# A change to a kernel

A Trainium2 kernel in raw Bass. Each change is traced through the code before it is run; then its result is given, and at the end why.

## The kernel

This version passes the check below.

~~~python
import concourse.bass as bass
from concourse import mybir
from contextlib import ExitStack
def dlrm_tower(nc, ids, picked_ids, dense, tables, w1_pairs, w1_dense, b1, w2, b2, w3, out):
    fp32 = mybir.dt.float32
    fp32r = mybir.dt.float32r
    int32 = mybir.dt.int32
    ALU = mybir.AluOpType
    ACT = mybir.ActivationFunctionType
    P = 128
    BATCH = out.shape[1]
    TILES = BATCH // P
    D = dense.shape[1]
    NT = len(tables)
    NF = NT + 1
    QUAD = 4
    NS = picked_ids.shape[0]
    TS = TILES - picked_ids.shape[1] // P
    picked_tables = tables[NT - NS:]
    TROWS = 125
    CHUNKS = [tbl.shape[0] // TROWS for tbl in picked_tables]
    KMAX = max(CHUNKS)
    MADE = [n - 1 for n in CHUNKS]
    SLOTS = 12
    LOADS = 3
    PARTS = 3
    SHIFTS = NF // 2
    PITCH = NF + SHIFTS
    KI = 9
    KP = NF // KI
    H1, H2 = w1_dense.shape[1], w2.shape[1]
    M1, M2 = H1 // P, H2 // P
    BLK = 32
    QUADRANTS = P // BLK
    def quads(t):
        n = NF if t < TS else NF - NS
        return [range(f, min(f + QUAD, n)) for f in range(0, n, QUAD)]
    STEPS = {
        (0, "start"): [("select", 0)],
        (0, 1): [("select", 1)],
        (0, 2): [("select", 2)],
        (0, 3): [("select", 3)],
        (0, 4): [("select", 4)],
        (0, 5): [("select", 5)],
        (0, 6): [("select", 6)],
        (0, "gram"): [("select", 7), ("pairs", 0), ("dense", 0)],
        (1, 0): [("layer1", 0), ("select", 8)],
        (1, 4): [("layer2", 0)],
        (2, 0): [("layer3", 0)],
        (2, 1): [("pairs", 1), ("dense", 1)],
        (2, 2): [("layer1", 1)],
        (2, 4): [("layer2", 1)],
        (3, 0): [("layer3", 1)],
        (3, 1): [("pairs", 2), ("dense", 2)],
        (3, 2): [("layer1", 2)],
        (3, 3): [("layer2", 2)],
        (3, "gram"): [("dense", 3), ("warm", 7), ("pairs", 3), ("layer3", 2), ("layer1", 3), ("layer2", 3), ("layer3", 3)],
    }
    def steps_after(t, q):
        return STEPS.get((t, q), [])
    RING = 3
    turn = {}
    for t, q in [(0, "start")] + [(t, q) for t in range(TILES) for q in [*range(len(quads(t))), "mid", "gram"]]:
        if q in range(len(quads(t))):
            turn["quad", t, q] = len(turn)
        for step in steps_after(t, q):
            if step[0] in ("select", "layer3"):
                turn[step] = len(turn)
    ctx = ExitStack()
    with ctx:
        def sb(name, shape, dt=fp32):
            return ctx.enter_context(nc.sbuf_tensor(name, shape, dt))
        def ps(name, shape):
            return ctx.enter_context(nc.psum_tensor(name, shape, fp32))
        def sem(name):
            return ctx.enter_context(nc.semaphore(name))
        ids_sb = sb("ids_sb", [P, TILES, NT], mybir.dt.int32)
        dense_sb = sb("dense_sb", [P, TILES, D])
        emb = [sb(f"emb{t}", [P, quads(t)[-1][-1], D]) for t in range(TILES)]
        identity = sb("identity", [P, P])
        feat_t = sb("feat_t", [P, TILES, P * NF + BLK - NF])
        feat_v = feat_t[:, :, 0:P * NF].rearrange("p t (b f) -> p t b f", f=NF)
        pairs = sb("pairs", [P, BLK * PITCH])
        packed = sb("packed", [P, 2, NF * SHIFTS])
        pairs_t = sb("pairs_t", [KI * SHIFTS, KP, P])
        h1_t = sb("h1_t", [P, M1, P])
        h2_t = sb("h2_t", [P, TILES, M2, P])
        ids_all = sb("ids_all", [P, LOADS, (TILES - TS) * P], int32)
        row_int = [sb(f"row_int{k}", [TROWS, k], int32) for k in sorted(set(CHUNKS))]
        row_of = {k: sb(f"row_of{k}", [TROWS, k]) for k in sorted(set(CHUNKS))}
        table_raw = sb("table_raw", [TROWS, LOADS, KMAX * D])
        table_hi = sb("table_hi", [TROWS, PARTS, KMAX * D], fp32r)
        table_lo = sb("table_lo", [TROWS, PARTS, KMAX * D], fp32r)
        distance = sb("distance", [TROWS, 2, (TILES - TS) * P])
        last_hot = sb("last_hot", [TROWS, 2, (TILES - TS) * P], fp32r)
        one_hot = sb("one_hot", [TROWS, SLOTS, (TILES - TS) * P], fp32r)
        y_row = sb("y_row", [1, BATCH])
        w1p_sb = sb("w1p_sb", [KI * SHIFTS, KP, H1])
        w1d_sb = sb("w1d_sb", [P, H1])
        w2_sb = sb("w2_sb", [P, M1, H2])
        w3_sb = sb("w3_sb", [P, M2])
        b1_sb = sb("b1_sb", [P, M1])
        b2_sb = sb("b2_sb", [P, M2])
        ring = [ps(f"ring{i}", [P, QUAD, P]) for i in range(RING)]
        gram_ps = ps("gram_ps", [P, BLK, BLK])
        pairs_t_ps = ps("pairs_t_ps", [P, QUAD, P])
        mlp_ps = [ps(f"mlp_ps{i}", [P, QUAD, P]) for i in range(2)]
        h1_ps = [mlp_ps[m % 2][:, m // 2, :] for m in range(M1)]
        h2_ps = [mlp_ps[0][:, M1 // 2, :], pairs_t_ps[:, KP, :]]
        ids_in = sem("ids_in")
        dense_in = sem("dense_in")
        weights_in = sem("weights_in")
        identity_zero = sem("identity_zero")
        identity_ready = sem("identity_ready")
        tail_zero = sem("tail_zero")
        gathered = [[sem(f"gathered_{t}_{q}") for q in range(len(quads(t)))] for t in range(TILES)]
        ring_filled = sem("ring_filled")
        ring_copied = sem("ring_copied")
        rows_numbered = sem("rows_numbered")
        row_of_ready = sem("row_of_ready")
        ids_all_in = [sem(f"ids_all_in{i}") for i in range(LOADS)]
        table_in = [sem(f"table_in{i}") for i in range(LOADS)]
        hi_ready = sem("hi_ready")
        lo_ready = sem("lo_ready")
        one_hot_ready = sem("one_hot_ready")
        one_hot_used = sem("one_hot_used")
        ids_all_used = sem("ids_all_used")
        distance_ready = sem("distance_ready")
        last_hot_ready = sem("last_hot_ready")
        gram_ready = sem("gram_ready")
        pairs_ready = sem("pairs_ready")
        packed_ready = sem("packed_ready")
        pairs_transposed = sem("pairs_transposed")
        pairs_t_ready = sem("pairs_t_ready")
        h1_summed = sem("h1_summed")
        h1_ready = [sem("h1_ready_dve"), sem("h1_ready_act")]
        h2_summed = sem("h2_summed")
        h2_ready = [sem("h2_ready_dve"), sem("h2_ready_act")]
        y_out = sem("y_out")
        block = ctx.enter_context(nc.Block())
        @block.sync
        def _(sp):
            sp.dma_start(ids_sb[:], ids).then_inc(ids_in, 16)
            def load_table(s):
                if s >= LOADS:
                    sp.wait_ge(ids_all_used, s - LOADS + 1)
                    sp.wait_ge(last_hot_ready, s - LOADS + 1)
                sp.dma_start(ids_all[:, s % LOADS, :],
                             picked_ids[s:s + 1, :].to_broadcast([P, picked_ids.shape[1]])).then_inc(
                                 ids_all_in[s % LOADS], 16)
                n = CHUNKS[s]
                rows = picked_tables[s].rearrange("(p k) d -> p (k d)", k=n)
                for a, b in ((0, 112), (112, TROWS)):
                    sp.dma_start(table_raw[a:b, s % LOADS, 0:n * D], rows[a:b, :]).then_inc(
                        table_in[s % LOADS], 16)
            load_table(0)
            sp.dma_start(dense_sb[:], dense.rearrange("(t p) d -> p t d", p=P)).then_inc(dense_in, 16)
            for s in range(1, NS):
                load_table(s)
                if s == LOADS + 2:
                    for dst, src in ((w1p_sb[:], w1_pairs), (w1d_sb[:], w1_dense),
                                     (w2_sb[:], w2.rearrange("(k p) n -> p k n", p=P)),
                                     (b1_sb[:], b1), (b2_sb[:], b2), (w3_sb[:], w3)):
                        sp.dma_start(dst, src).then_inc(weights_in, 16)
            sp.wait_ge(ring_copied, len(turn))
            sp.dma_start(out, y_row[:]).then_inc(y_out, 16)
            sp.wait_ge(y_out, 16)
        @block.gpsimd
        def _(pool):
            nc.gpsimd.memset(feat_t[:, :, P * NF:], 0.0).then_inc(tail_zero, 1)
            nc.gpsimd.memset(identity[:], 0.0).then_inc(identity_zero, 1)
            for rows in row_int:
                nc.gpsimd.iota(rows[:], pattern=[[1, rows.shape[1]]], base=0,
                               channel_multiplier=rows.shape[1]).then_inc(rows_numbered, 1)
            pool.wait_ge(identity_zero, 1)
            nc.gpsimd.affine_select(out=identity[:], in_=identity[:], compare_op=ALU.not_equal, fill=1.0,
                                    base=0, pattern=[[-1, P]], channel_multiplier=1).then_inc(identity_ready, 1)
            pool.wait_ge(ids_in, 16)
            for t in range(TILES):
                for q, features in enumerate(quads(t)):
                    for f in features:
                        if f > 0:
                            pool.indirect_dma_start(
                                emb[t][:, f - 1, :], None, tables[f - 1],
                                bass.IndirectOffsetOnAxis(ap=ids_sb[:, t, f - 1:f], axis=0),
                            ).then_inc(gathered[t][q], 16)
        @block.vector
        def _(dve):
            def make_one_hot(s):
                n, before = CHUNKS[s], sum(MADE[:s])
                dve.wait_ge(ids_all_in[s % LOADS], 16 * (s // LOADS + 1))
                for k in range(MADE[s]):
                    if k == (n - 2 if s == 0 else 2):
                        dve.wait_ge(hi_ready, s + 1)
                        nc.vector.tensor_tensor(table_lo[:, s % PARTS, 0:n * D], table_raw[:, s % LOADS, 0:n * D],
                                                table_hi[:, s % PARTS, 0:n * D].bitcast(fp32),
                                                ALU.subtract).then_inc(lo_ready, 1)
                    c = before + k
                    if c >= SLOTS:
                        dve.wait_ge(one_hot_used, c - SLOTS + 1)
                    last = nc.vector.tensor_scalar(one_hot[:, c % SLOTS, :], ids_all[0:TROWS, s % LOADS, :],
                                                   row_of[n][:, k:k + 1], None, ALU.is_equal)
                    last.then_inc(one_hot_ready, 1)
                dve.wait_ge(one_hot_ready, before + MADE[s])
                dve.wait_ge(lo_ready, s + 1)
                dve.sem_inc(ids_all_used, 1)
            def layer1(t):
                if t == 0:
                    dve.wait_ge(weights_in, 96)
                dve.wait_ge(h1_summed, 2 * t + 1)
                for m in range(0, M1, 2):
                    nc.vector.tensor_scalar(h1_t[:, m, :], h1_ps[m], b1_sb[:, m:m + 1], 0.0,
                                            ALU.add, ALU.max).then_inc(h1_ready[0], 1)
            def layer2(t):
                dve.wait_ge(h2_summed, M2 * t + 1)
                nc.vector.tensor_scalar(h2_t[:, t, 0, :], h2_ps[0], b2_sb[:, 0:1], 0.0,
                                        ALU.add, ALU.max).then_inc(h2_ready[0], 1)
            def take_steps(t, q):
                for step, i in steps_after(t, q):
                    if step == "select" and i + 1 < NS:
                        make_one_hot(i + 1)
                    if step == "layer1":
                        layer1(i)
                    if step == "layer2":
                        layer2(i)
            dve.wait_ge(rows_numbered, len(row_int))
            for rows in row_int:
                last = nc.vector.tensor_copy(row_of[rows.shape[1]][:], rows[:])
                last.then_inc(row_of_ready, 1)
            dve.wait_ge(row_of_ready, len(row_int))
            make_one_hot(0)
            take_steps(0, "start")
            for t in range(TILES):
                for q in range(len(quads(t))):
                    take_steps(t, q)
                take_steps(t, "mid")
                dve.wait_ge(gram_ready, t + 1)
                if t >= 1:
                    dve.wait_ge(packed_ready, t)
                by_j = gram_ps[:].rearrange("p g j -> p j g")
                to_j = pairs[:].rearrange("p (i j) -> p j i", j=PITCH)
                nc.vector.transpose(to_j[:, 1:NF, :], by_j[:, 1:NF, :])
                nc.vector.transpose(to_j[:, NF:PITCH, :], by_j[:, 0:SHIFTS, :]).then_inc(pairs_ready, 1)
                dve.wait_ge(pairs_ready, t + 1)
                if t >= 2:
                    dve.wait_ge(pairs_transposed, t - 1)
                rows = pairs[:, 1:1 + NF * (PITCH + 1)].rearrange("p (i s) -> p i s", i=NF)
                nc.vector.tensor_copy(packed[:, t % 2, :].rearrange("p (i s) -> p i s", i=NF),
                                      rows[:, :, 0:SHIFTS]).then_inc(packed_ready, 1)
                take_steps(t, "gram")
        @block.scalar
        def _(act):
            def round_table(s):
                act.wait_ge(table_in[s % LOADS], 32 * (s // LOADS + 1))
                if s >= PARTS:
                    act.wait_ge(ring_filled, turn["select", s - PARTS] + 1)
                nc.scalar.copy(table_hi[:, s % PARTS, 0:CHUNKS[s] * D],
                               table_raw[:, s % LOADS, 0:CHUNKS[s] * D]).then_inc(hi_ready, 1)
            def make_last_hot(s):
                k = CHUNKS[s] - 1
                act.wait_ge(ids_all_in[s % LOADS], 16 * (s // LOADS + 1))
                if s >= 2:
                    act.wait_ge(last_hot_ready, s - 1)
                nc.scalar.activation(distance[:, s % 2, :], ids_all[0:TROWS, s % LOADS, :], ACT.Square,
                                     bias=row_of[CHUNKS[s]][:, k:k + 1], scale=-1.0).then_inc(distance_ready, 1)
                act.wait_ge(distance_ready, s + 1)
                nc.scalar.activation(last_hot[:, s % 2, :], distance[:, s % 2, :], ACT.Relu,
                                     bias=1.0, scale=-1.0).then_inc(last_hot_ready, 1)
            def copy_selected(s):
                n = turn["select", s]
                act.wait_ge(ring_filled, n + 1)
                nc.scalar.copy(feat_v[:, TS:TILES, :, NF - NS + s],
                               ring[n % RING][:, 0:TILES - TS, :]).then_inc(ring_copied, 1)
            def copy_pairs(t):
                act.wait_ge(pairs_transposed, t + 1)
                nc.scalar.copy(pairs_t[:], pairs_t_ps[0:KI * SHIFTS, 0:KP, :]).then_inc(pairs_t_ready, 1)
            def layer1(t):
                if t == 0:
                    act.wait_ge(weights_in, 96)
                act.wait_ge(h1_summed, 2 * t + 2)
                for m in range(1, M1, 2):
                    nc.scalar.activation(h1_t[:, m, :], h1_ps[m], ACT.Relu,
                                         bias=b1_sb[:, m:m + 1]).then_inc(h1_ready[1], 1)
            def layer2(t):
                act.wait_ge(h2_summed, M2 * t + 2)
                nc.scalar.activation(h2_t[:, t, 1, :], h2_ps[1], ACT.Relu,
                                     bias=b2_sb[:, 1:2]).then_inc(h2_ready[1], 1)
            def layer3(t):
                n = turn["layer3", t]
                act.wait_ge(ring_filled, n + 1)
                nc.scalar.copy(y_row[:, t * P:(t + 1) * P], ring[n % RING][0:1, 0, :]).then_inc(ring_copied, 1)
            def take_steps(t, q):
                for step, i in steps_after(t, q):
                    if step == "select":
                        if i + 1 < NS:
                            make_last_hot(i + 1)
                        copy_selected(i)
                        if i + PARTS < NS:
                            round_table(i + PARTS)
                    if step == "pairs":
                        copy_pairs(i)
                    if step == "layer1":
                        layer1(i)
                    if step == "layer2":
                        layer2(i)
                    if step == "layer3":
                        layer3(i)
            act.wait_ge(row_of_ready, len(row_int))
            make_last_hot(0)
            for s in range(min(PARTS, NS)):
                round_table(s)
            take_steps(0, "start")
            for t in range(TILES):
                for q, features in enumerate(quads(t)):
                    n = turn["quad", t, q]
                    act.wait_ge(ring_filled, n + 1)
                    nc.scalar.copy(feat_v[:, t, :, features[0]:features[-1] + 1].rearrange("p b f -> p f b"),
                                   ring[n % RING][:, 0:len(features), :]).then_inc(ring_copied, 1)
                    take_steps(t, q)
                take_steps(t, "mid")
                take_steps(t, "gram")
        @block.tensor
        def _(pe):
            def ring_free(n):
                if n >= RING:
                    pe.wait_ge(ring_copied, n - RING + 1)
            def select(s):
                n, before = turn["select", s], sum(MADE[:s])
                ring_free(n)
                for k in range(CHUNKS[s]):
                    c = before + k
                    if k < MADE[s]:
                        pe.wait_ge(one_hot_ready, c + 1)
                        rows = one_hot[:, c % SLOTS, :]
                    else:
                        pe.wait_ge(last_hot_ready, s + 1)
                        rows = last_hot[:, s % 2, :]
                    if k == 0:
                        pe.wait_ge(hi_ready, s + 1)
                        pe.wait_ge(lo_ready, s + 1)
                    for part in (table_hi, table_lo):
                        last = nc.tensor.matmul(ring[n % RING][:, 0:TILES - TS, :],
                                                part[:, s % PARTS, k * D:(k + 1) * D], rows,
                                                start=(k == 0 and part is table_hi),
                                                stop=(k == CHUNKS[s] - 1 and part is table_lo))
                    last.then_inc(one_hot_used if k < MADE[s] else ring_filled, 1)
            def layer1_sum(m, weights, inputs, first=False, last=False):
                return nc.tensor.matmul(h1_ps[m], weights[:, m * P:(m + 1) * P], inputs,
                                        start=first and m < 2, stop=last, skip_group_check=True)
            BY_BANK = [*range(0, M1, 2), *range(1, M1, 2)]
            def transpose_pairs(t):
                pe.wait_ge(packed_ready, t + 1)
                if t >= 1:
                    pe.wait_ge(h2_ready[1], t)
                for k in range(KP):
                    last = nc.tensor.transpose(pairs_t_ps[0:KI * SHIFTS, k, :],
                                               packed[:, t % 2, KI * SHIFTS * k:KI * SHIFTS * (k + 1)],
                                               identity[:])
                last.then_inc(pairs_transposed, 1)
            def dense_part(t):
                if t == 0:
                    pe.wait_ge(weights_in, 96)
                for m in BY_BANK:
                    if t >= 1 and m < 2:
                        pe.wait_ge([h2_ready[0], h1_ready[1]][m], [t, (M1 // 2) * t][m])
                    layer1_sum(m, w1d_sb, feat_v[:, t, :, 0], first=True)
            def layer1(t):
                pe.wait_ge(pairs_t_ready, t + 1)
                for m in BY_BANK:
                    for k in range(KP):
                        last = layer1_sum(m, w1p_sb[:, k, :], pairs_t[:, k, :], last=(k == KP - 1))
                    if m >= M1 - 2:
                        last.then_inc(h1_summed, 1)
            def layer2(t):
                for half in range(2):
                    for m in range(M2):
                        for k in range(half, M1, 2):
                            if m == 0:
                                pe.wait_ge(h1_ready[half], (M1 // 2) * t + k // 2 + 1)
                            if m == 0 and k == 0:
                                pe.wait_ge(h1_ready[0], (M1 // 2) * (t + 1))
                            last = nc.tensor.matmul(h2_ps[m], w2_sb[:, k, m * P:(m + 1) * P], h1_t[:, k, :],
                                                    start=(k == 0), stop=(k == M1 - 1))
                        if half == 1:
                            last.then_inc(h2_summed, 1)
            def layer3(t):
                n = turn["layer3", t]
                ring_free(n)
                for k in range(M2):
                    pe.wait_ge(h2_ready[k], t + 1)
                    last = nc.tensor.matmul(ring[n % RING][0:1, 0, :], w3_sb[:, k:k + 1], h2_t[:, t, k, :],
                                            start=(k == 0), stop=(k == M2 - 1))
                last.then_inc(ring_filled, 1)
            def warm(count):
                n = turn["layer3", TILES - 2]
                ring_free(n)
                for _ in range(count):
                    nc.tensor.matmul(ring[n % RING][:, 0, :], identity[:], identity[:], start=True, stop=True)
            def take_steps(t, q):
                for step, i in steps_after(t, q):
                    {"select": select, "pairs": transpose_pairs, "dense": dense_part, "layer1": layer1,
                     "layer2": layer2, "layer3": layer3, "warm": warm}[step](i)
            take_steps(0, "start")
            pe.wait_ge(identity_ready, 1)
            pe.wait_ge(dense_in, 16)
            pe.wait_ge(tail_zero, 1)
            for t in range(TILES):
                for q, features in enumerate(quads(t)):
                    n = turn["quad", t, q]
                    pe.wait_ge(gathered[t][q], 16 * sum(1 for f in features if f > 0))
                    ring_free(n)
                    for k, f in enumerate(features):
                        rows = emb[t][:, f - 1, :] if f > 0 else dense_sb[:, t, :]
                        last = nc.tensor.transpose(ring[n % RING][:, k, :], rows, identity[:])
                    last.then_inc(ring_filled, 1)
                    take_steps(t, q)
                gathered_last = turn["quad", t, len(quads(t)) - 1]
                pe.wait_ge(ring_copied, 1 + (gathered_last if t < TS else max(gathered_last, turn.get(("select", NS - 1), 0))))
                if t >= 1:
                    pe.wait_ge(pairs_ready, t)
                for g in range(BLK):
                    if g == BLK // 2:
                        take_steps(t, "mid")
                    for c in range(QUADRANTS):
                        at = (BLK * c + g) * NF
                        last = nc.tensor.matmul(gram_ps[BLK * c:BLK * (c + 1), g, 0:NF],
                                                feat_t[:, t, at:at + BLK], feat_t[:, t, at:at + NF],
                                                start=True, stop=True)
                last.then_inc(gram_ready, 1)
                take_steps(t, "gram")
_TABLES = 26
_FEATURES = _TABLES + 1
_P = 128
_SELECTED = (6, 7, 9, 14, 16, 17, 18, 1, 5)
_SELECTED_FROM = 1
_ORDER = tuple(f for f in range(_TABLES) if f not in _SELECTED) + _SELECTED
def _pair_rows():
    import numpy as _np
    row = {}
    for a in range(_FEATURES):
        for b in range(a + 1, _FEATURES):
            row[a, b] = len(row)
    feature = (0,) + tuple(f + 1 for f in _ORDER)
    rows = []
    for i in range(_FEATURES):
        for s in range(1, _FEATURES // 2 + 1):
            rows.append(row[tuple(sorted((feature[i], feature[(i + s) % _FEATURES])))])
    return _np.array(rows)
def kernel(**inputs):
    import numpy as _np
    import concourse.bacc as _bacc
    from concourse import mybir as _mybir
    from concourse.bass_utils import run_bass_kernel_spmd as _run
    ids = _np.asarray(inputs["ids"])[:, list(_ORDER)]
    w1 = _np.asarray(inputs["W_top1"])
    batch = ids.shape[0]
    rows = _pair_rows()
    laid_out = {
        "ids": ids.reshape(batch // _P, _P, _TABLES).transpose(1, 0, 2),
        "picked_ids": ids[_SELECTED_FROM * _P:, _TABLES - len(_SELECTED):].T,
        "dense": _np.asarray(inputs["r_dense_features"]),
        "w1_pairs": w1[rows].reshape(3, len(rows) // 3, -1).transpose(1, 0, 2),
        "w1_dense": w1[len(rows):],
        "b1": _np.asarray(inputs["b_top1"]).reshape(-1, _P).T,
        "w2": _np.asarray(inputs["W_top2"]),
        "b2": _np.asarray(inputs["b_top2"]).reshape(-1, _P).T,
        "w3": _np.asarray(inputs["W_top3"]).reshape(-1, _P).T,
    }
    for f in range(_TABLES):
        laid_out[f"tbl_{f}"] = _np.asarray(inputs[f"tbl_{f}"])
    nc = _bacc.Bacc("TRN2", target_bir_lowering=False, num_devices=1)
    arrays, aps = {}, {}
    for name, a in laid_out.items():
        a = _np.ascontiguousarray(a)
        arrays[f"in_{name}_dram"] = a
        aps[name] = nc.dram_tensor(f"in_{name}_dram", a.shape, _mybir.dt.from_np(a.dtype),
                                   kind="ExternalInput").ap()
    out = nc.dram_tensor("out_dram", (1, batch), _mybir.dt.float32, kind="ExternalOutput").ap()
    dlrm_tower(nc, aps["ids"], aps["picked_ids"], aps["dense"], [aps[f"tbl_{f}"] for f in _ORDER],
               aps["w1_pairs"], aps["w1_dense"], aps["b1"], aps["w2"], aps["b2"], aps["w3"], out)
    r = _run(nc, [arrays], core_ids=[0])
    return r.results[0]["out_dram"].reshape(batch, 1)
~~~

## The check

Each version is built for the chip and then run in the instruction-level simulator with its race detector on. The run must end, and the outputs must be finite and agree with the reference within bounds. A version can fail by a data race, a semaphore race, a deadlock, NaN or inf, wrong values, a read of memory that it has not written, or a refusal by the build. The simulator fills memory that was never written with NaN and refuses most reads of bytes that still belong to an earlier tile.

## Change 1, to the kernel above

~~~diff
--- before.py
+++ after.py
@@ -53,8 +53,8 @@
         (3, 0): [("layer3", 1)],
         (3, 1): [("pairs", 2), ("dense", 2)],
         (3, 2): [("layer1", 2)],
-        (3, 3): [("layer2", 2)],
-        (3, "gram"): [("dense", 3), ("warm", 7), ("pairs", 3), ("layer3", 2), ("layer1", 3), ("layer2", 3), ("layer3", 3)],
+        (3, 3): [("dense", 3)],
+        (3, "gram"): [("layer2", 2), ("warm", 3), ("pairs", 3), ("layer3", 2), ("layer1", 3), ("layer2", 3), ("layer3", 3)],
     }
     def steps_after(t, q):
         return STEPS.get((t, q), [])
~~~

### Trace

1. The single hunk edits `STEPS`. Key `(3, 3)` changes from `("layer2", 2)` to `("dense", 3)`. Key `(3, "gram")` loses its leading `("dense", 3)`, gains a leading `("layer2", 2)`, and `warm` drops from 7 to 3. This touches the PE order of writes to `h1_ps` and `h2_ps` (banks `mlp_ps[0]`, `mlp_ps[1]`, `pairs_t_ps`), the places of `layer2(2)` on DVE and ACT, and the semaphores `h2_ready`, `h1_ready`, `h2_summed`. No shape or buffer changes.

2. Are the keys reached? `kernel` slices `picked_ids` from row 128, so `TS` = 1 whatever the batch; the keys name tiles 0 to 3, so TILES is 4. `_SELECTED` has 9 entries: NS = 9, NF = 27. For t = 3, `n = NF - NS` = 18, giving quads 0-3, 4-7, 8-11, 12-15, 16-17, so q runs 0 to 4. Key `(3, 3)` is reached on every engine.

3. Does `turn` move? It counts quads, `select` and `layer3` only. Neither `dense` nor `layer2` takes a turn, and `layer3(2)` stays in `(3, "gram")` ahead of `layer3(3)`. Ring numbering and the final `sp.wait_ge(ring_copied, len(turn))` are unchanged.

4. Does the shorter `warm` matter? `warm(3)` writes `ring[n % RING][:, 0, :]` with n = `turn["layer3", 2]`, after `ring_free(n)`. The later `layer3(2)` starts its own group with `start=(k == 0)` in the same bank on the same queue. Nothing counts warm matmuls, so three instead of seven changes no semaphore value.

5. PE program order for t = 3 is now: quad 0, `layer3(1)`; quad 1, `transpose_pairs(2)`, `dense_part(2)`; quad 2, `layer1(2)`; quad 3, `dense_part(3)`; quad 4; the gram matmuls; then `layer2(2)`, `warm`, `transpose_pairs(3)`, and so on.

6. What does `dense_part(3)` wait for? `BY_BANK` begins with m = 0, and `if t >= 1 and m < 2` gives `pe.wait_ge([h2_ready[0], h1_ready[1]][m], [t, (M1 // 2) * t][m])`, hence `h2_ready[0] >= 3`. This stands before any dense matmul of tile 3.

7. Who raises `h2_ready[0]`? Only DVE's `layer2(t)`, by its `tensor_scalar` ending in `.then_inc(h2_ready[0], 1)`, once per tile. First trip: `layer2(0)` at `(1, 4)` makes 1, which is what `dense_part(1)` at `(2, 1)` needs. Middle trip: `layer2(1)` at `(2, 4)` makes 2, which `dense_part(2)` at `(3, 1)` needs. Both were already issued by PE before the wait, so those trips close.

8. The third increment must come from DVE `layer2(2)`. It begins with `dve.wait_ge(h2_summed, M2 * t + 1)`; `h2_ps` has two entries, so M2 = 2 and the value is 5.

9. Who raises `h2_summed` to 5? PE's `layer2` adds one per m in its second half, two per tile. After `layer2(0)` and `layer2(1)` the value is 4. The fifth increment belongs to PE `layer2(2)`, now in `(3, "gram")`, after `dense_part(3)` in PE's own stream.

10. Can another increment satisfy either wait? `sem_inc` appears only for `ids_all_used`; `h2_ready[1]` is a separate semaphore raised by ACT. A semaphore wait blocks the instructions behind it in PE's stream; the reorder window described in the Trainium skill (TensorE page) pulls only LDWEIGHTS ahead of matmuls, so it cannot complete `layer2(2)` past this wait. No path exists.

11. The state at the stop: PE is at `h2_ready[0] >= 3` with value 2. DVE has done `layer1(2)` at `(3, 2)` and reaches `dve.wait_ge(gram_ready, 4)` at the end of tile 3; PE has issued only three gram groups, so DVE stays there before even reaching its `layer2(2)`. ACT copies quad 3, then waits for quad 4 in `ring_filled`. SP waits for the full `ring_copied`. All four are held by PE.

12. Would data be at fault before that? The start flag of `dense_part(3)` at m = 0 would clear bank `mlp_ps[0]`, which holds `h2_ps[0]`, but the wait of step 6 stands ahead of it, so that matmul is never issued. The preceding `layer1(2)` waits `pairs_t_ready >= 3`, raised by ACT `copy_pairs(2)` at `(3, 1)`, and closes. Tiles 0 to 2 keep their order.

13. Weighing: one fault, certain on every schedule. PE waits for `h2_ready[0]` = 3, which needs `h2_summed` = 5, which only a later PE step supplies. No earlier race or bad value is introduced. The forecast is that the run will stop in a deadlock in tile 3.

Verdict before the run: it deadlocks (chance of passing: 2 in 100).

### Result

The version deadlocked.

~~~text
DeadlockException: Deadlock detected!
simulate(): machine quiescent with 29 timeline(s) still parked — deadlock:
  core 0 I-100: parked on SemWait { wait: SyncWait { sync_type: semaphore, id: 129, ant_name: Some("ring_copied"), wait_mode: sem_ge_imm, wait_value: Some(35), wait_reg: None }, receive_overhead_ns: 0 }
  core 0 I-1615: parked on SemWait { wait: SyncWait { sync_type: semaphore, id: 154, ant_name: Some("h2_ready_dve"), wait_mode: sem_ge_imm, wait_value: Some(3), wait_reg: None }, receive_overhead_ns: 29 }
  core 0 I-1826: parked on SemWait { wait: SyncWait { sync_type: semaphore, id: 96, ant_name: Some("barrier_Pool_Activation_PE_DVE_SP_gather"), wait_mode: sem_ge_imm, wait_value: Some(4), wait_reg: None }, receive_overhead_ns: 8 }
  core 0 I-559: parked on SemWait { wait: SyncWait { sync_type: semaphore, id: 145, ant_name: Some("gram_ready"), wait_mode: sem_ge_imm, wait_value: Some(4), wait_reg: None }, receive_overhead_ns: 11 }
  core 0 I-727: parked on SemWait { wait: SyncWait { sync_type: semaphore, id: 128, ant_name: Some("ring_filled"), wait_mode: sem_ge_imm, wait_value: Some(33), wait_reg: None }, receive_overhead_ns: 8 }
[cut]
~~~

## Trying a fix

Steps 6 to 9 found it: I-1615 is PE's wait on `h2_ready_dve` for 3; I-559 (`gram_ready` 4) and I-727 (`ring_filled` 33) follow. The message is cut. `layer2(2)` must precede `dense_part(3)`: both use `mlp_ps[0]`, whose start flags clear the bank, so weakening the wait fails.

~~~diff
--- before.py
+++ after.py
@@ -54,6 +54,6 @@
         (3, 1): [("pairs", 2), ("dense", 2)],
         (3, 2): [("layer1", 2)],
-        (3, 3): [("dense", 3)],
-        (3, "gram"): [("layer2", 2), ("warm", 3), ("pairs", 3), ("layer3", 2), ("layer1", 3), ("layer2", 3), ("layer3", 3)],
+        (3, 3): [("layer2", 2), ("dense", 3)],
+        (3, "gram"): [("warm", 3), ("pairs", 3), ("layer3", 2), ("layer1", 3), ("layer2", 3), ("layer3", 3)],
     }
     def steps_after(t, q):
~~~

PE now raises `h2_summed` to 5 before its wait, and DVE reaches `layer2(2)` at `(3, 3)` without `gram_ready`. The early dense step and `warm` 3 stay. New risk: `dense_part(3)` reads feature 0 while ACT writes other features of tile 3. Quad 0 is turn 27; `ring_free(31)` waits for 29 copies, so feature 0 is ready. The remaining risk is a detector that treats interleaved columns as overlapping. Chance of passing: 88 in 100.

The patched version passed the check.

The run confirms that the deadlock is gone, and no race showed where `dense_part(3)` reads feature 0; the patched version was not run on a chip. The patch cures the fault, keeping the early dense step and `warm` at 3 but giving up the deferral of `layer2(2)`. "clear the bank" holds for the written-bits, not the data. With `layer2(2)` back at `(3, 3)`, `("dense", 3)` under a key `(3, 4)` would also come after it.

## Why change 1 failed

The deciding rule is that an engine's stream does not pass its own unmet wait; the code shows which wait that is, and that the PE `layer2(2)` on which DVE's increment depends stands behind it in the same stream. The original kernel was protected by `layer2(2)` at `(3, 3)` and `dense(3)` only under `"gram"`. A chip would hang too (not run): the Trainium skill's page on debugging hangs names unsatisfiable semaphore waits as a cause.

The trace in hindsight. The forecast was right, and by the real cause. Steps 6 to 9 decided it and hold. Step 11 placed the tensor, vector and scalar engines and SP where the message has them parked; it did not mention the wait on the closing barrier, which the message also lists and which follows from the same stop. Step 2 inferred four tiles from the keys of `STEPS`, since the batch is not printed; the awaited `ring_copied` count of 35, which is 22 quads, 9 selects and 4 layer3 steps, agrees with it. Its "on every engine" is too wide: only the tensor, vector and scalar engines call `take_steps`. Step 12's question is settled for the failing run, because the parked wait stands ahead of that matmul.

To carry over. When a step is moved, earlier or later, in a schedule table shared by several engines, trace for each semaphore value that it awaits or feeds the chain of instructions that raises it. Check that no link of that chain stands behind the wait in the waiting engine's own stream, or, on another engine, behind a wait that needs the blocked instructions first.
